# A change to a kernel

A Trainium2 kernel in Tile. Each change is traced through the code before it is run; then its result is given, and at the end why.

## The inputs

From the reference program:

~~~python
kernel_name = 'mk_adj_preln_d2_adj_512_4bbcff'
def setup_inputs(seed: int = 0):
    np.random.seed(seed)
    _w = jnp.asarray
    def _rec_inputs():
        import jax
        import jax.numpy as jnp
        _gk = jax.random.key(seed)
        x = -0.0003929 + 0.9999 * jax.random.normal(jax.random.fold_in(_gk, 1), (128, 128, 512), jnp.float32)
        _w = (1.0 + jnp.arange(128, dtype=jnp.float32)) ** -0.5
        _w = _w / _w.mean()
        _pij = jnp.clip(0.0625 * _w[:, None] * _w[None, :], 0.0, 1.0)
        _a = jax.random.uniform(jax.random.fold_in(_gk, 2), (128, 128)) < _pij
        _a = jnp.logical_or(_a, jnp.eye(128, dtype=bool))
        _af = _a.astype(jnp.float32)
        _af = _af * jax.random.uniform(jax.random.fold_in(_gk, 3), (128, 128), jnp.float32, 0.05, 1)
        adj = _af
        return x, adj
    x, adj = _rec_inputs()
    def _L0_gnn_setup():
        import jax, jax.numpy as jnp
        import numpy as np
        B, N, D, O = (8, 4096, 512, 512)
        key = jax.random.key(seed)
        k1, k2, k3, k4 = jax.random.split(key, 4)
        x = jax.random.normal(k1, (B, N, D), dtype=jnp.float32)
        adj = jax.random.uniform(k2, (N, N), dtype=jnp.float32)
        weight = jax.random.normal(k3, (D, O), dtype=jnp.float32) * 0.02
        bias = jax.random.normal(k4, (O,), dtype=jnp.float32) * 0.02
        return {'x': x, 'adj': adj, 'weight': weight, 'bias': bias}
    _L0_gnn_all = _L0_gnn_setup()
    _L0_gnn_in = {k: v for k, v in _L0_gnn_all.items() if k in ('weight', 'bias', )}
    del _L0_gnn_all
    def _L1_gnn_setup():
        import jax, jax.numpy as jnp
        import numpy as np
        B, N, D, H = (16, 1025, 512, 8)
        LN_EPS = 1e-05
        def _make_mask(key, n):
            n_proto = n - 1
            adj = jax.random.bernoulli(key, 0.03, (n_proto, n_proto)).astype(jnp.float32)
            adj = jnp.clip(adj + adj.T + jnp.eye(n_proto, dtype=jnp.float32), 0.0, 1.0)
            mask = jnp.zeros((n, n), dtype=jnp.float32)
            mask = mask.at[0, :].set(1.0).at[:, 0].set(1.0)
            mask = mask.at[1:, 1:].set(adj)
            return mask
        key = jax.random.key(seed)
        ks = jax.random.split(key, 7)
        s = 1.0 / np.sqrt(D)
        return {'x': jax.random.normal(ks[0], (B, N, D), dtype=jnp.float32), 'w_qkv': jax.random.uniform(ks[1], (D, 3 * D), dtype=jnp.float32, minval=-s, maxval=s), 'w_proj': jax.random.uniform(ks[2], (D, D), dtype=jnp.float32, minval=-s, maxval=s), 'b_proj': jnp.zeros((D,), dtype=jnp.float32), 'ln_gamma': jnp.ones((D,), dtype=jnp.float32), 'ln_beta': jnp.zeros((D,), dtype=jnp.float32), 'attn_mask': _make_mask(ks[3], N)}
    _L1_gnn_all = _L1_gnn_setup()
    _L1_gnn_in = {k: v for k, v in _L1_gnn_all.items() if k in ('w_qkv', 'w_proj', 'b_proj', 'ln_gamma', 'ln_beta', )}
    del _L1_gnn_all
    return {
        "x": x,
        "adj": adj,
        "L0_gnn_weight": _L0_gnn_in["weight"],
        "L0_gnn_bias": _L0_gnn_in["bias"],
        "L1_gnn_w_qkv": _L1_gnn_in["w_qkv"],
        "L1_gnn_w_proj": _L1_gnn_in["w_proj"],
        "L1_gnn_b_proj": _L1_gnn_in["b_proj"],
        "L1_gnn_ln_gamma": _L1_gnn_in["ln_gamma"],
        "L1_gnn_ln_beta": _L1_gnn_in["ln_beta"],
    }
~~~

## The kernel

This version passes the check below.

~~~python
import heapq
from contextlib import ExitStack
import concourse.bass as bass
import concourse.tile as tile
from concourse import mybir
from concourse.masks import make_identity
from concourse._compat import with_exitstack
F32 = mybir.dt.float32
AF = mybir.ActivationFunctionType
ALU = mybir.AluOpType
AX = mybir.AxisListType
P = 128
EPS = 1e-5
MASKED = 1e30
@with_exitstack
def kernel_body(
    ctx: ExitStack,
    tc: tile.TileContext,
    x: bass.AP,
    adj: bass.AP,
    w0: bass.AP,
    b0: bass.AP,
    w_qkv: bass.AP,
    w_proj: bass.AP,
    b_proj: bass.AP,
    gamma: bass.AP,
    beta: bass.AP,
    out: bass.AP,
):
    nc = tc.nc
    B, N, D = x.shape
    H = 8
    HD = D // H
    C = D // P
    G = 4
    Q, R = 4, 32
    F = D // 2
    assert N == P and HD * 2 == P and B % G == 0
    scale = HD ** -0.5
    const = ctx.enter_context(tc.tile_pool(name="const", bufs=1))
    work = ctx.enter_context(tc.tile_pool(name="work", bufs=2))
    stat = ctx.enter_context(tc.tile_pool(name="stat", bufs=8))
    dram = ctx.enter_context(tc.tile_pool(name="dram", bufs=3, space=bass.MemoryType.DRAM))
    psum = ctx.enter_context(tc.tile_pool(name="psum", bufs=1, space=bass.MemoryType.PSUM))
    ctx.enter_context(tc.manual_schedule())
    X, H0, YT, X1, X1D, H1, H1T, WQ, QKT, V, S, PT, OT, O, X1B, LEFT0, LEFT1, LEFT2 = ({} for _ in range(18))
    def load(i):
        X[i] = work.tile([P, D], F32, name="x", bufs=6)
        nc.sync.dma_start(out=X[i], in_=x[i])
    for i in range(2):
        load(i)
    adj_sb = const.tile([P, P], F32)
    nc.sync.dma_start(out=adj_sb, in_=adj)
    w0_sb = const.tile([P, 7, 2, F], F32)
    wp_sb = const.tile([P, 7, 2, F], F32)
    b0_b = const.tile([P, D], F32)
    bp_b = const.tile([P, D], F32)
    gamma_b = const.tile([P, D], F32)
    beta_b = const.tile([P, D], F32)
    def block(w, row, col):
        return w[row * F:(row + 1) * F, col:col + F].rearrange("(c p) o -> p c o", p=P)
    def load_square(w_sb, w):
        for k, row, col in ((0, 0, 0), (4, 0, F), (5, 1, 0), (3, 1, F)):
            nc.sync.dma_start(out=w_sb[:, k], in_=block(w, row, col))
    def broadcast(t, src):
        nc.sync.dma_start(out=t, in_=src.partition_broadcast(P))
    def combine(eng, b11, b12, b21, b22, t1, t2, t3, t4):
        eng.tensor_tensor(t1, b12, b11, op=ALU.subtract)
        eng.tensor_tensor(t2, b22, t1, op=ALU.subtract)
        eng.tensor_tensor(t3, b22, b12, op=ALU.subtract)
        eng.tensor_tensor(t4, b21, t2, op=ALU.subtract)
    def combine_square(eng, w):
        combine(eng, w[:, 0], w[:, 4], w[:, 5], w[:, 3], w[:, 1], w[:, 2], w[:, 4], w[:, 6])
    load_square(w0_sb, w0)
    for i in range(2, 4):
        load(i)
    broadcast(b0_b, b0)
    KINDS = range(3)
    def qkv_block(kind, row, col):
        return block(w_qkv, row, 2 * D + col * F if kind == 2 else col * D + kind * F)
    SUMS = {(kind, k): dram.tile([P, 2, F], F32, name=f"wt{kind}{k}", bufs=1) for kind in KINDS for k in (1, 2, 4, 6)}
    def combine_qkv(t, kind):
        bs, ts = ([work.tile([P, 2, 2, F], F32, name=n, bufs=1) for n in names] for names in (("sx", "pT"), ("s", "e")))
        bs, ts = ([t_[:, n] for t_ in ts_ for n in range(2)] for ts_ in (bs, ts))
        for n, b in enumerate(bs):
            nc.sync.dma_start(out=b, in_=qkv_block(kind, n // 2, n % 2))
        def sums():
            combine(nc.vector, *bs, *ts)
            for k, t_ in zip((1, 2, 4, 6), ts):
                nc.sync.dma_start(out=SUMS[kind, k], in_=t_)
        put(t, sums)
    def fetch(g, kind, k):
        t = WQ[g, kind, k] = work.tile([P, 2, F], F32, name="wq", bufs=5)
        plain = {0: (0, 0), 3: (1, 1), 5: (1, 0)}
        nc.sync.dma_start(out=t, in_=qkv_block(kind, *plain[k]) if k in plain else SUMS[kind, k])
    ident = const.tile([P, P], F32)
    make_identity(nc, ident)
    minus_half = const.tile([P, 1], F32)
    nc.vector.memset(minus_half, -0.5)
    adjT = const.tile([P, P], F32)
    maskb = const.tile([P, P], F32)
    def turn_adj():
        pa = psum.tile([P, P], F32, tag="at", name="pa", bufs=2)
        nc.tensor.transpose(pa, adj_sb, ident)
        nc.scalar.copy(adjT, pa)
    def make_mask():
        edge = const.tile([P, P], F32)
        some = const.tile([P, 1], F32)
        nc.vector.tensor_scalar(edge, adj_sb, 0.0, None, op0=ALU.not_equal)
        nc.vector.tensor_reduce(some, edge, AX.X, ALU.max)
        nc.vector.reciprocal(some, some)
        nc.vector.tensor_scalar(some, some, 0.0, None, op0=ALU.mult)
        nc.vector.tensor_scalar(edge, edge, 1.0, MASKED, op0=ALU.subtract, op1=ALU.mult)
        nc.vector.tensor_scalar(maskb, edge, some, None, op0=ALU.add)
    def stats_of(src):
        st = stat.tile([P, nc.vector.BN_STATS_DIM], F32, name="st")
        nc.vector.bn_stats(st, src)
        mv = stat.tile([P, nc.vector.BN_AGGR_DIM], F32, name="mv")
        nc.vector.bn_aggr(mv, st)
        ve = stat.tile([P, 1], F32, name="ve")
        nc.vector.tensor_scalar(ve, mv[:, 1:2], EPS, None, op0=ALU.add)
        rs = stat.tile([P, 1], F32, name="rs")
        nc.gpsimd.tensor_tensor(rs, ve, minus_half, op=ALU.pow)
        return mv[:, 0:1], rs
    def relu_norm(dst, src, mean, rs):
        shift = stat.tile([P, 1], F32, name="shift")
        nc.vector.tensor_scalar(shift, mean, rs, -1.0, op0=ALU.mult, op1=ALU.mult)
        nc.scalar.activation(dst, src, AF.Relu, bias=shift, scale=rs)
    def exchange(t, dst, src):
        w = src.shape[2]
        d = dram.tile([P, Q, w], F32, name=f"d{w}")
        nc.sync.dma_start(out=d, in_=src)
        put(t + 3, exchange_back, dst, d)
    def exchange_back(dst, d):
        for q in range(Q):
            nc.sync.dma_start(out=dst[q * R:(q + 1) * R, :, :],
                              in_=d[:, q, :].rearrange("(n r) w -> r n w", n=Q))
    def left_factors(t, gap, a11, a12, a21, a22, name):
        s1, s2, s3, s4 = (work.tile(list(a11.shape), F32, name=f"{name}{k}", bufs=1) for k in range(4))
        def combine(k, *a):
            put(t + k * gap, lambda: nc.gpsimd.tensor_tensor(*a[:3], op=a[3]))
        combine(0, s1, a21, a22, ALU.add)
        combine(1, s2, s1, a11, ALU.subtract)
        combine(2, s4, a12, s2, ALU.subtract)
        combine(3, s3, a11, a21, ALU.subtract)
        return a11, s1, s2, s4, s3, a12, a22
    PLAN = (("x", "start", 0), ("y", "start", 3), ("x", "start", 1), ("y", "add", 1), ("x", "add", 3),
            ("z", "add", 0), ("x", "start", 2))
    def seven(tags, product, start, results, after):
        banks = {}
        for k, (b, how, n) in enumerate(PLAN):
            t = yield
            first = k in (0, 1, 5)
            if first:
                banks[b] = psum.tile([P, 2, F], F32, tag=tags[b], name=f"p{tags[b]}", bufs=2 if b == "z" else 1)
            product(k, banks[b], first, k in (3, 5, 6))
            if how == "start":
                put(t + after, start, n, banks[b])
            else:
                put(t + after, add, results[n], banks[b])
    def add(c, p):
        nc.vector.tensor_tensor(c, p.rearrange("p a f -> p (a f)")[:, :c.shape[1]] if len(c.shape) == 2 else p, c,
                                op=ALU.add)
    def norm0(i, t):
        x_ = X[i]
        h0 = H0[i] = work.tile([P, D], F32, name="h0", bufs=2)
        mv, rs = stats_of(x_)
        put(t + 3.5, relu_norm, h0, x_, mv, rs)
        put(t + 5, lambda: nc.gpsimd.tensor_tensor(x_, x_, b0_b, op=ALU.add))
    def mix(i, t):
        p = psum.tile([P, C, P], F32, tag="at", name="pmix", bufs=2)
        for c in range(C):
            nc.tensor.matmul(p[:, c, :], lhsT=H0[i][:, c * P:(c + 1) * P], rhs=adjT, start=True, stop=True)
        del H0[i]
        if i % 2 == 0:
            YT[i // 2] = work.tile([P, C, 2, P], F32, name="yT")
        put(t + 1, nc.scalar.copy, YT[i // 2][:, :, i % 2, :], p)
    def pair_left(j, t, src, left, name):
        y = src.pop(j)
        left[j] = left_factors(t, 1.7, y[:, 0:2, 0, :], y[:, 2:4, 0, :], y[:, 0:2, 1, :], y[:, 2:4, 1, :], name)
    def pair_chain(left, w_sb, tiles, addend):
        def product(k, p, first, last):
            for c in range(2):
                nc.tensor.matmul(p[:, 0, :], lhsT=left[k][:, c, :], rhs=w_sb[:, k, c, :], start=first and c == 0,
                                 stop=last and c == 1, skip_group_check=True)
        results = [t[:, n * F:(n + 1) * F] for t in tiles for n in range(2)]
        def start(n, p):
            nc.vector.tensor_tensor(results[n], p[:, 0, :], addend[n // 2][:, n % 2 * F:(n % 2 + 1) * F], op=ALU.add)
        return seven({"x": "d0", "y": "d1", "z": "z"}, product, start, results, 1.0)
    def layer0(j):
        for b in (2 * j, 2 * j + 1):
            X1[b] = work.tile([P, D], F32, name="x1", bufs=3)
        return pair_chain(LEFT0.pop(j), w0_sb, (X1[2 * j], X1[2 * j + 1]), (X.pop(2 * j), X.pop(2 * j + 1)))
    def norm1(i, t):
        put(t + 3.5, norm1_out, i, t + 3.5, *stats_of(X1[i]))
    def norm1_out(i, t, mean, rs):
        h1 = work.tile([P, Q, C, R], F32, name="h1")
        relu_norm(h1.rearrange("p q c r -> p c q r"), X1[i].rearrange("p (c q r) -> p c q r", c=C, q=Q),
                  mean, rs)
        H1[i] = work.tile([P, Q, C * R], F32, name="h1x")
        exchange(t + 1.5, H1[i], h1.rearrange("p q c r -> p q (c r)"))
        nc.gpsimd.tensor_tensor(X1[i], X1[i], beta_b, op=ALU.add)
        X1D[i] = dram.tile([P, D], F32, name="x1d", bufs=16)
        nc.sync.dma_start(out=X1D[i], in_=X1.pop(i))
    def flip(i):
        g, j = divmod(i, G)
        if j == 0:
            H1T[g] = work.tile([P, C, G, P], F32, name="h1T")
        nc.vector.transpose(H1T[g][:, :, j, :].rearrange("p c (q r) -> p q c r", q=Q),
                            H1.pop(i).rearrange("p q (c r) -> p q c r", c=C))
    def group_left(g, t):
        h = H1T.pop(g)
        LEFT1[g] = left_factors(t, 2.8, h[:, 0:2, 0:2, :], h[:, 2:4, 0:2, :], h[:, 0:2, 2:4, :], h[:, 2:4, 2:4, :], "hsum")
    def qkv(g, kind):
        if kind == 0:
            QKT[g] = [work.tile([P, 2 * C, 2, P], F32, name="qkT", bufs=3) for _ in range(2)]
        if kind == 2:
            V[g] = [work.tile([P, 2, D], F32, name="v", bufs=3) for _ in range(2)]
            results = [t[:, :, n * F:(n + 1) * F] for t in V[g] for n in range(2)]
        else:
            results = [t[:, n * C + 2 * kind:n * C + 2 * kind + 2].rearrange("p m b n -> p m (b n)")
                       for t in QKT[g] for n in range(2)]
        def product(k, p, first, last):
            left, w = LEFT1[g][k], WQ.pop((g, kind, k))
            for half in range(2):
                for c in range(2):
                    if kind == 2:
                        lhsT, rhs = left[:, c, half, :], w[:, c, :]
                    else:
                        lhsT, rhs = w[:, c, half * P:(half + 1) * P], left[:, c].rearrange("p b n -> p (b n)")
                    nc.tensor.matmul(p[:, half, :], lhsT=lhsT, rhs=rhs, start=first and half == 0 and c == 0,
                                     stop=last and c == 1, skip_group_check=True)
        def start(n, p):
            nc.scalar.copy(results[n], p)
        odd = (3 * g + kind) % 2
        return seven({"x": f"c{odd}", "y": f"c{1 - odd}", "z": "z"}, product, start, results, 1.9)
    def scores(i, t):
        g, j = divmod(i, G)
        qk = QKT[g][j // 2]
        ps = [psum.tile([P, C, P], F32, tag="at", name=f"ps{e}", bufs=2) for e in range(2)]
        for c in range(C):
            for e in range(2):
                r = slice(e * HD, (e + 1) * HD)
                nc.tensor.matmul(ps[e][:, c, :], lhsT=qk[r, c, j % 2, :], rhs=qk[r, C + c, j % 2, :],
                                 start=True, stop=True)
        put(t + 1.2, softmax_mask, i, t + 1.2, ps)
    def softmax_mask(i, t, ps):
        s = work.tile([P, 2 * C, P], F32, name="s", bufs=1)
        m4 = maskb.unsqueeze(1).to_broadcast([P, C, P])
        for e in range(2):
            nc.vector.tensor_tensor(s[:, e * C:(e + 1) * C, :], ps[e], m4, op=ALU.add)
        mx = stat.tile([P, H], F32, name="mx")
        nc.vector.tensor_reduce(mx, s, AX.X, ALU.max)
        nc.vector.tensor_scalar(mx, mx, -scale, None, op0=ALU.mult)
        put(t + 3, softmax_exp, i, t + 3, s, mx)
    def softmax_exp(i, t, s, shift):
        e = work.tile([P, Q, H, R], F32, name="e", bufs=1)
        sm = stat.tile([P, H], F32, name="sm")
        def exps(heads):
            for h in heads:
                nc.scalar.activation(e[:, :, h, :], s[:, h, :].rearrange("p (q r) -> p q r", q=Q), AF.Exp,
                                     bias=shift[:, h:h + 1], scale=scale, accum_out=sm[:, h:h + 1])
        exps(range(H // 2))
        put(t + 2, exps, range(H // 2, H))
        put(t + 4.2, softmax_divide, i, t + 4.2, e, sm)
    def softmax_divide(i, t, e, sm):
        nc.vector.reciprocal(sm, sm)
        nc.gpsimd.tensor_tensor(e, e, sm.unsqueeze(1).unsqueeze(3).to_broadcast([P, Q, H, R]), op=ALU.mult)
        S[i] = work.tile([P, Q, H * R], F32, name="sx", bufs=1)
        exchange(t + 2, S[i], e.rearrange("p q h r -> p q (h r)"))
    def flip_probs(i):
        PT[i] = work.tile([P, 2 * C, P], F32, name="pT", bufs=1)
        nc.vector.transpose(PT[i].rearrange("p h (q r) -> p q h r", q=Q),
                            S.pop(i).rearrange("p q (h r) -> p q h r", h=H))
    def attend(i, t):
        v = V[i // G][i % G // 2][:, i % 2, :]
        p = psum.tile([P, C, P], F32, tag="at", name="po", bufs=2)
        for c in range(C):
            for e in range(2):
                h = (2 * c + e) * HD
                nc.tensor.matmul(p[e * HD:(e + 1) * HD, c, :], lhsT=v[:, h:h + HD],
                                 rhs=PT[i][:, e * C + c, :], start=True, stop=True)
        del PT[i]
        if i % 2 == 0:
            OT[i // 2] = work.tile([P, C, 2, P], F32, name="oT")
        put(t + 1.2, nc.scalar.copy, OT[i // 2][:, :, i % 2, :], p)
    def project(j):
        for b in (2 * j, 2 * j + 1):
            O[b] = work.tile([P, D], F32, name="o", bufs=3)
        return pair_chain(LEFT2.pop(j), wp_sb, (O[2 * j], O[2 * j + 1]), (bp_b, bp_b))
    def reload(i):
        X1B[i] = work.tile([P, D], F32, name="x1b", bufs=2)
        nc.sync.dma_start(out=X1B[i], in_=X1D.pop(i))
    def finish(i, t):
        o = O.pop(i)
        mean, rs = stats_of(o)
        t_ = work.tile([P, D], F32, name="t", bufs=2)
        nc.vector.scalar_tensor_tensor(t_, o, mean, gamma_b, op0=ALU.subtract, op1=ALU.mult)
        nc.gpsimd.tensor_tensor(o, o, X1B.pop(i), op=ALU.add)
        put(t + 6, finish_out, i, t_, rs, o)
    def finish_out(i, t_, rs, o):
        nc.vector.scalar_tensor_tensor(t_, t_, rs, o, op0=ALU.mult, op1=ALU.add)
        nc.sync.dma_start(out=out[i], in_=t_)
    SLOT, FILL, DRAIN = 18.2, 7.0, 10.0
    BEGIN, END = -3, B - 3
    later, count = [], [0]
    def put(t, f, *a):
        count[0] += 1
        heapq.heappush(later, (t, count[0], f, a))
    def when(i, part):
        n = SLOT if BEGIN <= i < END else FILL if i < BEGIN else DRAIN
        s = (i * SLOT if BEGIN <= i <= END else BEGIN * SLOT + (i - BEGIN) * FILL if i < BEGIN
             else END * SLOT + (i - END) * DRAIN)
        return s + part * n
    def at(i, part, f, n, top=B, timed=True):
        if 0 <= n < top:
            t = when(i, part)
            put(t, f, n, *((t,) if timed else ()))
    def run(make, times):
        c = []
        def step(t, k):
            if k == 0:
                c.append(make())
                next(c[0])
            try:
                c[0].send(t)
            except StopIteration:
                pass
        for k, t in enumerate(times):
            put(t, step, t, k)
    PAIR = (0.155, 0.30, 0.40, 0.54, 0.685, 0.79, 0.935)
    for i in range(-11, B + 4):
        at(i, 0.0, load, i + 13, timed=False)
        at(i, 0.0, scores, i)
        at(i, 0.35, mix, i + 10)
        at(i, 0.45, flip_probs, i - 1, timed=False)
        at(i, 0.52, norm0, i + 11)
        at(i, 0.735, attend, i - 1)
        if i % 2 == 0:
            j = (i + 8) // 2
            if 0 <= j < B // 2:
                put(when(i - 1, 0.35) + 2, pair_left, j, when(i - 1, 0.35) + 2, YT, LEFT0, "ysum")
                run(lambda j=j: layer0(j), [when(i, p) for p in PAIR])
                at(i, 0.97, norm1, 2 * j)
                at(i + 1, 0.3, norm1, 2 * j + 1)
            for b in (i + 6, i + 7):
                at(i, 0.57 + 0.05 * (b % 2), flip, b, timed=False)
        else:
            j = (i - 3) // 2
            if 0 <= j < B // 2:
                put(when(i - 1, 0.735) + 2, pair_left, j, when(i - 1, 0.735) + 2, OT, LEFT2, "osum")
                run(lambda j=j: project(j), [when(i, p) for p in PAIR])
                at(i, 0.5, reload, 2 * j, timed=False)
                at(i, 0.8, reload, 2 * j + 1, timed=False)
                at(i, 0.97, finish, 2 * j)
                at(i + 1, 0.3, finish, 2 * j + 1)
    steps = []
    for g in range(B // G):
        i = g * G - 3
        put(when(i - 1, 0.72), group_left, g, when(i - 1, 0.72))
        times = [when(i + n, p) for n in range(G) for p in (0.06, 0.205, 0.445, 0.59, 0.84) + ((0.97,) if n == 3 else ())]
        for kind in KINDS:
            run(lambda g=g, kind=kind: qkv(g, kind), times[7 * kind:7 * kind + 7])
        steps += [(t, g, n // 7, n % 7) for n, t in enumerate(times)]
    for n, (t, *a) in enumerate(steps):
        put(steps[n - 4][0] + 0.1 if n >= 4 else t - 10, fetch, *a)
    put(when(-10, 0.3), combine_square, nc.vector, w0_sb)
    put(when(-10, 0.2), turn_adj)
    put(when(-8, 0.9), make_mask)
    for kind, t in enumerate((when(-9, 0.2), when(-4, 0.0), when(-2, 0.1))):
        put(t, combine_qkv, t + 7, kind)
    put(when(-6, 0.5), load_square, wp_sb, w_proj)
    for t, src in ((beta_b, beta), (bp_b, b_proj), (gamma_b, gamma)):
        put(when(-8, 0.5), broadcast, t, src)
    put(when(-1, 0.5), combine_square, nc.gpsimd, wp_sb)
    while later:
        t, _, f, a = heapq.heappop(later)
        f(*a)
_INS = ["x", "adj", "L0_gnn_weight", "L0_gnn_bias", "L1_gnn_w_qkv", "L1_gnn_w_proj", "L1_gnn_b_proj",
        "L1_gnn_ln_gamma", "L1_gnn_ln_beta"]
_OUTS = [((128, 128, 512), "float32")]
def kernel(**inputs):
    import numpy as _np
    import concourse.bacc as _bacc
    import concourse.tile as _tile
    from concourse import mybir as _mybir
    from concourse.bass_utils import run_bass_kernel_spmd as _run
    nc = _bacc.Bacc("TRN2", target_bir_lowering=False, num_devices=1)
    arrays, args = {}, []
    for name in _INS:
        a = _np.ascontiguousarray(inputs[name])
        arrays[f"in_{name}_dram"] = a
        args.append(nc.dram_tensor(f"in_{name}_dram", a.shape, _mybir.dt.from_np(a.dtype), kind="ExternalInput").ap())
    for i, (shape, dtype) in enumerate(_OUTS):
        dt = _mybir.dt.from_np(_np.dtype(dtype))
        args.append(nc.dram_tensor(f"out_{i}_dram", shape, dt, kind="ExternalOutput").ap())
    with _tile.TileContext(nc) as tc:
        kernel_body(tc, *args)
    r = _run(nc, [arrays], core_ids=[0])
    got = tuple(r.results[0][f"out_{i}_dram"] for i in range(len(_OUTS)))
    return got[0]
~~~

## The check

Each version is built for the chip and then run in the instruction-level simulator with its race detector on. The run must end, and the outputs must be finite and agree with the reference within bounds. A version can fail by a data race, a semaphore race, a deadlock, NaN or inf, wrong values, a read of memory that it has not written, or a refusal by the build. The simulator fills memory that was never written with NaN and refuses most reads of bytes that still belong to an earlier tile. Tile gives a tile its slot at its first write; tiles of one tag take their slots in the order in which the code first writes them, while other ready work may be reordered; a deadlock over slots is found when the kernel is built.

## Change 1, to the kernel above

~~~diff
--- before.py
+++ after.py
@@ -80,7 +80,8 @@
         return block(w_qkv, row, 2 * D + col * F if kind == 2 else col * D + kind * F)
     SUMS = {(kind, k): dram.tile([P, 2, F], F32, name=f"wt{kind}{k}", bufs=1) for kind in KINDS for k in (1, 2, 4, 6)}
     def combine_qkv(t, kind):
-        bs, ts = ([work.tile([P, 2, 2, F], F32, name=n, bufs=1) for n in names] for names in (("sx", "pT"), ("s", "e")))
+        bs, ts = ([work.tile([P, 2, 2, F], F32, name=n, bufs=bufs) for n, bufs in names]
+                  for names in ((("sx", 1), ("pT", 2)), (("s", 2), ("e", 1))))
         bs, ts = ([t_[:, n] for t_ in ts_ for n in range(2)] for ts_ in (bs, ts))
         for n, b in enumerate(bs):
             nc.sync.dma_start(out=b, in_=qkv_block(kind, n // 2, n % 2))
@@ -95,12 +96,12 @@
         nc.sync.dma_start(out=t, in_=qkv_block(kind, *plain[k]) if k in plain else SUMS[kind, k])
     ident = const.tile([P, P], F32)
     make_identity(nc, ident)
-    minus_half = const.tile([P, 1], F32)
+    minus_half = const.tile([P, 2], F32)
     nc.vector.memset(minus_half, -0.5)
     adjT = const.tile([P, P], F32)
     maskb = const.tile([P, P], F32)
     def turn_adj():
-        pa = psum.tile([P, P], F32, tag="at", name="pa", bufs=2)
+        pa = psum.tile([P, P], F32, tag="at", name="pa", bufs=4)
         nc.tensor.transpose(pa, adj_sb, ident)
         nc.scalar.copy(adjT, pa)
     def make_mask():
@@ -112,25 +113,25 @@
         nc.vector.tensor_scalar(some, some, 0.0, None, op0=ALU.mult)
         nc.vector.tensor_scalar(edge, edge, 1.0, MASKED, op0=ALU.subtract, op1=ALU.mult)
         nc.vector.tensor_scalar(maskb, edge, some, None, op0=ALU.add)
-    def stats_of(src):
-        st = stat.tile([P, nc.vector.BN_STATS_DIM], F32, name="st")
-        nc.vector.bn_stats(st, src)
-        mv = stat.tile([P, nc.vector.BN_AGGR_DIM], F32, name="mv")
-        nc.vector.bn_aggr(mv, st)
-        ve = stat.tile([P, 1], F32, name="ve")
-        nc.vector.tensor_scalar(ve, mv[:, 1:2], EPS, None, op0=ALU.add)
-        rs = stat.tile([P, 1], F32, name="rs")
+    def stats_of(pair):
+        mv = stat.tile([P, 2, nc.vector.BN_AGGR_DIM], F32, name="mv")
+        for n, src in enumerate(pair):
+            st = stat.tile([P, nc.vector.BN_STATS_DIM], F32, name="st")
+            nc.vector.bn_stats(st, src)
+            nc.vector.bn_aggr(mv[:, n], st)
+        ve = stat.tile([P, 2], F32, name="ve")
+        nc.vector.tensor_scalar(ve, mv[:, :, 1], EPS, None, op0=ALU.add)
+        rs = stat.tile([P, 2], F32, name="rs")
         nc.gpsimd.tensor_tensor(rs, ve, minus_half, op=ALU.pow)
-        return mv[:, 0:1], rs
-    def relu_norm(dst, src, mean, rs):
-        shift = stat.tile([P, 1], F32, name="shift")
-        nc.vector.tensor_scalar(shift, mean, rs, -1.0, op0=ALU.mult, op1=ALU.mult)
-        nc.scalar.activation(dst, src, AF.Relu, bias=shift, scale=rs)
+        shift = stat.tile([P, 2], F32, name="shift")
+        def shifts():
+            nc.vector.scalar_tensor_tensor(shift, mv[:, :, 0], -1.0, rs, op0=ALU.mult, op1=ALU.mult)
+        return shifts, [dict(bias=shift[:, n:n + 1], scale=rs[:, n:n + 1]) for n in range(2)]
     def exchange(t, dst, src):
         w = src.shape[2]
         d = dram.tile([P, Q, w], F32, name=f"d{w}")
         nc.sync.dma_start(out=d, in_=src)
-        put(t + 3, exchange_back, dst, d)
+        put(t, exchange_back, dst, d)
     def exchange_back(dst, d):
         for q in range(Q):
             nc.sync.dma_start(out=dst[q * R:(q + 1) * R, :, :],
@@ -152,23 +153,30 @@
             t = yield
             first = k in (0, 1, 5)
             if first:
-                banks[b] = psum.tile([P, 2, F], F32, tag=tags[b], name=f"p{tags[b]}", bufs=2 if b == "z" else 1)
+                banks[b] = psum.tile([P, 2, F], F32, tag=tags[b], name="pz" if b == "z" else f"p{tags[b]}",
+                                      bufs=4 if b == "z" else 1)
             product(k, banks[b], first, k in (3, 5, 6))
             if how == "start":
-                put(t + after, start, n, banks[b])
+                put(t + after[k], start, n, banks[b])
             else:
-                put(t + after, add, results[n], banks[b])
+                put(t + after[k], add, results[n], banks[b])
     def add(c, p):
         nc.vector.tensor_tensor(c, p.rearrange("p a f -> p (a f)")[:, :c.shape[1]] if len(c.shape) == 2 else p, c,
                                 op=ALU.add)
-    def norm0(i, t):
-        x_ = X[i]
-        h0 = H0[i] = work.tile([P, D], F32, name="h0", bufs=2)
-        mv, rs = stats_of(x_)
-        put(t + 3.5, relu_norm, h0, x_, mv, rs)
-        put(t + 5, lambda: nc.gpsimd.tensor_tensor(x_, x_, b0_b, op=ALU.add))
+    def norm0(j, t):
+        pair = 2 * j, 2 * j + 1
+        shifts, args = stats_of([X[i] for i in pair])
+        put(t + 3, shifts)
+        def relu(i, arg):
+            h0 = H0[i] = work.tile([P, D], F32, name="h0", bufs=2)
+            nc.scalar.activation(h0, X[i], AF.Relu, **arg)
+        def bias(x_):
+            nc.gpsimd.tensor_tensor(x_, x_, b0_b, op=ALU.add)
+        for i, arg in zip(pair, args):
+            put(h0_at(i), relu, i, arg)
+            put(h0_at(i) + 2, bias, X[i])
     def mix(i, t):
-        p = psum.tile([P, C, P], F32, tag="at", name="pmix", bufs=2)
+        p = psum.tile([P, C, P], F32, tag="at", name="pmix", bufs=4)
         for c in range(C):
             nc.tensor.matmul(p[:, c, :], lhsT=H0[i][:, c * P:(c + 1) * P], rhs=adjT, start=True, stop=True)
         del H0[i]
@@ -178,7 +186,7 @@
     def pair_left(j, t, src, left, name):
         y = src.pop(j)
         left[j] = left_factors(t, 1.7, y[:, 0:2, 0, :], y[:, 2:4, 0, :], y[:, 0:2, 1, :], y[:, 2:4, 1, :], name)
-    def pair_chain(left, w_sb, tiles, addend):
+    def pair_chain(left, w_sb, tiles, addend, x, y):
         def product(k, p, first, last):
             for c in range(2):
                 nc.tensor.matmul(p[:, 0, :], lhsT=left[k][:, c, :], rhs=w_sb[:, k, c, :], start=first and c == 0,
@@ -186,21 +194,28 @@
         results = [t[:, n * F:(n + 1) * F] for t in tiles for n in range(2)]
         def start(n, p):
             nc.vector.tensor_tensor(results[n], p[:, 0, :], addend[n // 2][:, n % 2 * F:(n % 2 + 1) * F], op=ALU.add)
-        return seven({"x": "d0", "y": "d1", "z": "z"}, product, start, results, 1.0)
+        return seven({"x": x, "y": y, "z": "at"}, product, start, results, [1.0] * 7)
     def layer0(j):
         for b in (2 * j, 2 * j + 1):
             X1[b] = work.tile([P, D], F32, name="x1", bufs=3)
-        return pair_chain(LEFT0.pop(j), w0_sb, (X1[2 * j], X1[2 * j + 1]), (X.pop(2 * j), X.pop(2 * j + 1)))
-    def norm1(i, t):
-        put(t + 3.5, norm1_out, i, t + 3.5, *stats_of(X1[i]))
-    def norm1_out(i, t, mean, rs):
+        return pair_chain(LEFT0.pop(j), w0_sb, (X1[2 * j], X1[2 * j + 1]), (X.pop(2 * j), X.pop(2 * j + 1)),
+                          "d0", "d1")
+    def norm1(j, t):
+        pair = 2 * j, 2 * j + 1
+        shifts, args = stats_of([X1[i] for i in pair])
+        put(t + 3, shifts)
+        for n, (i, arg) in enumerate(zip(pair, args)):
+            put(t + 3 + n, norm1_out, i, t + 3 + n, arg)
+    def norm1_out(i, t, arg):
         h1 = work.tile([P, Q, C, R], F32, name="h1")
-        relu_norm(h1.rearrange("p q c r -> p c q r"), X1[i].rearrange("p (c q r) -> p c q r", c=C, q=Q),
-                  mean, rs)
+        nc.scalar.activation(h1.rearrange("p q c r -> p c q r"), X1[i].rearrange("p (c q r) -> p c q r", c=C, q=Q),
+                             AF.Relu, **arg)
         H1[i] = work.tile([P, Q, C * R], F32, name="h1x")
-        exchange(t + 1.5, H1[i], h1.rearrange("p q c r -> p q (c r)"))
+        exchange(t + 4.5, H1[i], h1.rearrange("p q c r -> p q (c r)"))
+        put(t + 1.5, keep_x1, i)
+    def keep_x1(i):
         nc.gpsimd.tensor_tensor(X1[i], X1[i], beta_b, op=ALU.add)
-        X1D[i] = dram.tile([P, D], F32, name="x1d", bufs=16)
+        X1D[i] = dram.tile([P, D], F32, name="x1d", bufs=20)
         nc.sync.dma_start(out=X1D[i], in_=X1.pop(i))
     def flip(i):
         g, j = divmod(i, G)
@@ -233,26 +248,31 @@
         def start(n, p):
             nc.scalar.copy(results[n], p)
         odd = (3 * g + kind) % 2
-        return seven({"x": f"c{odd}", "y": f"c{1 - odd}", "z": "z"}, product, start, results, 1.9)
+        after = [1.9] * 7
+        if kind == 2:
+            after[1] = 6.2
+        return seven({"x": f"c{odd}", "y": f"c{1 - odd}", "z": "at"}, product, start, results, after)
     def scores(i, t):
         g, j = divmod(i, G)
         qk = QKT[g][j // 2]
-        ps = [psum.tile([P, C, P], F32, tag="at", name=f"ps{e}", bufs=2) for e in range(2)]
+        ps = [psum.tile([P, C, P], F32, tag="at", name=f"ps{e}", bufs=4) for e in range(2)]
         for c in range(C):
             for e in range(2):
                 r = slice(e * HD, (e + 1) * HD)
                 nc.tensor.matmul(ps[e][:, c, :], lhsT=qk[r, c, j % 2, :], rhs=qk[r, C + c, j % 2, :],
                                  start=True, stop=True)
-        put(t + 1.2, softmax_mask, i, t + 1.2, ps)
-    def softmax_mask(i, t, ps):
-        s = work.tile([P, 2 * C, P], F32, name="s", bufs=1)
+        put(t + 1, softmax_mask, i, ps)
+    def softmax_mask(i, ps):
+        s = work.tile([P, 2 * C, P], F32, name="s", bufs=2)
         m4 = maskb.unsqueeze(1).to_broadcast([P, C, P])
         for e in range(2):
             nc.vector.tensor_tensor(s[:, e * C:(e + 1) * C, :], ps[e], m4, op=ALU.add)
+        put(softmax_at(i), softmax_max, i, softmax_at(i), s)
+    def softmax_max(i, t, s):
         mx = stat.tile([P, H], F32, name="mx")
         nc.vector.tensor_reduce(mx, s, AX.X, ALU.max)
         nc.vector.tensor_scalar(mx, mx, -scale, None, op0=ALU.mult)
-        put(t + 3, softmax_exp, i, t + 3, s, mx)
+        put(t + 1.4, softmax_exp, i, t + 1.4, s, mx)
     def softmax_exp(i, t, s, shift):
         e = work.tile([P, Q, H, R], F32, name="e", bufs=1)
         sm = stat.tile([P, H], F32, name="sm")
@@ -267,14 +287,14 @@
         nc.vector.reciprocal(sm, sm)
         nc.gpsimd.tensor_tensor(e, e, sm.unsqueeze(1).unsqueeze(3).to_broadcast([P, Q, H, R]), op=ALU.mult)
         S[i] = work.tile([P, Q, H * R], F32, name="sx", bufs=1)
-        exchange(t + 2, S[i], e.rearrange("p q h r -> p q (h r)"))
+        exchange(max(t + 5, read_at(i)), S[i], e.rearrange("p q h r -> p q (h r)"))
     def flip_probs(i):
-        PT[i] = work.tile([P, 2 * C, P], F32, name="pT", bufs=1)
+        PT[i] = work.tile([P, 2 * C, P], F32, name="pT", bufs=2)
         nc.vector.transpose(PT[i].rearrange("p h (q r) -> p q h r", q=Q),
                             S.pop(i).rearrange("p q (h r) -> p q h r", h=H))
     def attend(i, t):
         v = V[i // G][i % G // 2][:, i % 2, :]
-        p = psum.tile([P, C, P], F32, tag="at", name="po", bufs=2)
+        p = psum.tile([P, C, P], F32, tag="at", name="po", bufs=4)
         for c in range(C):
             for e in range(2):
                 h = (2 * c + e) * HD
@@ -287,35 +307,35 @@
     def project(j):
         for b in (2 * j, 2 * j + 1):
             O[b] = work.tile([P, D], F32, name="o", bufs=3)
-        return pair_chain(LEFT2.pop(j), wp_sb, (O[2 * j], O[2 * j + 1]), (bp_b, bp_b))
+        return pair_chain(LEFT2.pop(j), wp_sb, (O[2 * j], O[2 * j + 1]), (bp_b, bp_b), "d1", "d0")
     def reload(i):
         X1B[i] = work.tile([P, D], F32, name="x1b", bufs=2)
         nc.sync.dma_start(out=X1B[i], in_=X1D.pop(i))
-    def finish(i, t):
-        o = O.pop(i)
-        mean, rs = stats_of(o)
-        t_ = work.tile([P, D], F32, name="t", bufs=2)
-        nc.vector.scalar_tensor_tensor(t_, o, mean, gamma_b, op0=ALU.subtract, op1=ALU.mult)
-        nc.gpsimd.tensor_tensor(o, o, X1B.pop(i), op=ALU.add)
-        put(t + 6, finish_out, i, t_, rs, o)
-    def finish_out(i, t_, rs, o):
-        nc.vector.scalar_tensor_tensor(t_, t_, rs, o, op0=ALU.mult, op1=ALU.add)
-        nc.sync.dma_start(out=out[i], in_=t_)
-    SLOT, FILL, DRAIN = 18.2, 7.0, 10.0
-    BEGIN, END = -3, B - 3
+    def finish(j, t):
+        pair = 2 * j, 2 * j + 1
+        shifts, args = stats_of([O[i] for i in pair])
+        put(t + 3, shifts)
+        for n, (i, arg) in enumerate(zip(pair, args)):
+            put(t + 1 + 3 * n, lambda i=i: nc.gpsimd.tensor_tensor(X1B[i], X1B[i], O[i], op=ALU.add))
+            put(t + 3 + 3 * n, finish_out, i, t + 3 + 3 * n, arg)
+    def finish_out(i, t, arg):
+        n = work.tile([P, D], F32, name="t", bufs=2)
+        nc.scalar.activation(n, O.pop(i), AF.Identity, **arg)
+        put(t + 1.5, lambda: nc.gpsimd.tensor_tensor(n, n, gamma_b, op=ALU.mult))
+        put(t + 3, finish_last, i, n, X1B.pop(i))
+    def finish_last(i, n, x1):
+        nc.gpsimd.tensor_tensor(n, n, x1, op=ALU.add)
+        nc.sync.dma_start(out=out[i], in_=n)
+    SLOT, FILL = 17.8, 7.0
+    BEGIN, LAST = -3, B - G
     later, count = [], [0]
     def put(t, f, *a):
         count[0] += 1
         heapq.heappush(later, (t, count[0], f, a))
-    def when(i, part):
-        n = SLOT if BEGIN <= i < END else FILL if i < BEGIN else DRAIN
-        s = (i * SLOT if BEGIN <= i <= END else BEGIN * SLOT + (i - BEGIN) * FILL if i < BEGIN
-             else END * SLOT + (i - END) * DRAIN)
-        return s + part * n
-    def at(i, part, f, n, top=B, timed=True):
-        if 0 <= n < top:
-            t = when(i, part)
-            put(t, f, n, *((t,) if timed else ()))
+    def when(i, us):
+        if i < BEGIN:
+            return BEGIN * SLOT + (i - BEGIN + us / SLOT) * FILL
+        return i * SLOT + us
     def run(make, times):
         c = []
         def step(t, k):
@@ -328,51 +348,84 @@
                 pass
         for k, t in enumerate(times):
             put(t, step, t, k)
-    PAIR = (0.155, 0.30, 0.40, 0.54, 0.685, 0.79, 0.935)
-    for i in range(-11, B + 4):
-        at(i, 0.0, load, i + 13, timed=False)
-        at(i, 0.0, scores, i)
-        at(i, 0.35, mix, i + 10)
-        at(i, 0.45, flip_probs, i - 1, timed=False)
-        at(i, 0.52, norm0, i + 11)
-        at(i, 0.735, attend, i - 1)
-        if i % 2 == 0:
-            j = (i + 8) // 2
-            if 0 <= j < B // 2:
-                put(when(i - 1, 0.35) + 2, pair_left, j, when(i - 1, 0.35) + 2, YT, LEFT0, "ysum")
-                run(lambda j=j: layer0(j), [when(i, p) for p in PAIR])
-                at(i, 0.97, norm1, 2 * j)
-                at(i + 1, 0.3, norm1, 2 * j + 1)
-            for b in (i + 6, i + 7):
-                at(i, 0.57 + 0.05 * (b % 2), flip, b, timed=False)
+    def scores_at(i):
+        if i < LAST:
+            return when(i - i % 2, 2 + i % 2)
+        return when(LAST, 2) + (i - LAST) * 8.5
+    def softmax_at(i):
+        if i < LAST and i % 2:
+            return when(i, 0.5)
+        return scores_at(i) + 3
+    def h0_at(i):
+        return when(i - 11 - i % 2, 13.2 if i % 2 else 12)
+    def read_at(i):
+        return when(i + 1, 9) if i < LAST and i % 2 else 0
+    def flip_at(i):
+        if i < LAST:
+            return when(i + 1, 15) if i % 2 else when(i + 2, 7.4)
+        return scores_at(i) + 20.5
+    def attend_at(i):
+        if i < LAST:
+            return when(min(i - i % 2 + 4, LAST + 1), i % 2)
+        return scores_at(i) + 22
+    def stage(t, f, n, *a, bound=B):
+        if 0 <= n < bound:
+            put(t, f, n, *a)
+    PAIR = ((5.6, 8.2, 10.8, 12.5, 15.0, 15.9, 18.5), (3.2, 5.8, 8.4, 10.1, 12.7, 13.5, 16.1))
+    GROUP = (3.9, 6.5, 9.05, 13.3, 16.75), (1.5, 4.1, 6.7, 11.0, 14.4)
+    for i in range(-11, B):
+        stage(when(i, 0), load, i + 13)
+        t = when(i, (11.6, 9.2)[i % 2])
+        stage(t, mix, i + 10, t)
+        if i % 2:
+            stage(t - 4, norm0, (i + 11) // 2, t - 4, bound=B // 2)
+        if i >= 0:
+            put(scores_at(i), scores, i, scores_at(i))
+            put(flip_at(i), flip_probs, i)
+            put(attend_at(i), attend, i, attend_at(i))
+    idle = when(LAST, 13)
+    for j in range(B // 2):
+        a, b = 2 * j, 2 * j + 1
+        i = a - 8
+        t = when(i - 1, 12)
+        put(t, pair_left, j, t, YT, LEFT0, "ysum")
+        run(lambda j=j: layer0(j), [when(i, p) for p in PAIR[0]])
+        put(when(i + 1, 2.2), norm1, j, when(i + 1, 2.2))
+        put(when(i + 2, 7.5), flip, a)
+        put(when(i + 2, 9), flip, b)
+        i = a + 5
+        t = attend_at(b) + 2
+        put(t, pair_left, j, t, OT, LEFT2, "osum")
+        if i < LAST:
+            times = [when(i, p) for p in PAIR[1]]
+            end = when(i + 1, 9.5)
         else:
-            j = (i - 3) // 2
-            if 0 <= j < B // 2:
-                put(when(i - 1, 0.735) + 2, pair_left, j, when(i - 1, 0.735) + 2, OT, LEFT2, "osum")
-                run(lambda j=j: project(j), [when(i, p) for p in PAIR])
-                at(i, 0.5, reload, 2 * j, timed=False)
-                at(i, 0.8, reload, 2 * j + 1, timed=False)
-                at(i, 0.97, finish, 2 * j)
-                at(i + 1, 0.3, finish, 2 * j + 1)
+            times = [max(t, idle) + 1 + k * 1.4 for k in range(7)]
+            idle = times[6] + 1
+            end = times[6] + 2
+        run(lambda j=j: project(j), times)
+        put(end - 7, reload, a)
+        put(end - 4, reload, b)
+        put(end, finish, j, end)
     steps = []
     for g in range(B // G):
         i = g * G - 3
-        put(when(i - 1, 0.72), group_left, g, when(i - 1, 0.72))
-        times = [when(i + n, p) for n in range(G) for p in (0.06, 0.205, 0.445, 0.59, 0.84) + ((0.97,) if n == 3 else ())]
+        put(when(i - 1, 13), group_left, g, when(i - 1, 13))
+        times = sorted(when(i + n, p) for n in range(G) for p in GROUP[(i + n) % 2] + ((13.1,) if n == 0 else ()))
         for kind in KINDS:
             run(lambda g=g, kind=kind: qkv(g, kind), times[7 * kind:7 * kind + 7])
         steps += [(t, g, n // 7, n % 7) for n, t in enumerate(times)]
     for n, (t, *a) in enumerate(steps):
         put(steps[n - 4][0] + 0.1 if n >= 4 else t - 10, fetch, *a)
-    put(when(-10, 0.3), combine_square, nc.vector, w0_sb)
-    put(when(-10, 0.2), turn_adj)
-    put(when(-8, 0.9), make_mask)
-    for kind, t in enumerate((when(-9, 0.2), when(-4, 0.0), when(-2, 0.1))):
+    put(when(-10, 5), combine_square, nc.vector, w0_sb)
+    put(when(-10, 4), turn_adj)
+    put(when(-8, 16), make_mask)
+    for kind, t in enumerate((when(-9, 4), when(-4, 0), when(-2, 2))):
         put(t, combine_qkv, t + 7, kind)
-    put(when(-6, 0.5), load_square, wp_sb, w_proj)
+    put(when(-6, 9), load_square, wp_sb, w_proj)
     for t, src in ((beta_b, beta), (bp_b, b_proj), (gamma_b, gamma)):
-        put(when(-8, 0.5), broadcast, t, src)
-    put(when(-1, 0.5), combine_square, nc.gpsimd, wp_sb)
+        put(when(-8, 9), broadcast, t, src)
+    put(when(-1, 9), combine_square, nc.gpsimd, wp_sb)
     while later:
         t, _, f, a = heapq.heappop(later)
         f(*a)
~~~

### Trace

1. Hunks in order.
 - `combine_qkv`: tags pT and s get 2 slots each.
 - `minus_half`: becomes [P,2].
 - PSUM tag "at": 4 buffers. It now also serves z, in place of the z tag.
 - `stats_of`: takes a pair; mv is [P,2,2], ve/rs/shift are [P,2].
 - `exchange`: the read-back is put at t, and callers pass the later t.
 - `seven`: `after` is a list per step.
 - `norm0`, `norm1`, `finish`: work on a pair. `finish` uses `AF.Identity` and gpsimd. x1d gets 20 buffers.
 - `pair_chain`: bank tags become arguments.
 - softmax: split into mask and max.
 - Timetable: `when(i, us)`, `PAIR`, `GROUP` and the `*_at` functions are rewritten.

2. PSUM. Tags at(4) + d0 + d1 + c0 + c1 = 8 banks of 2 KiB, and [P,4,128] F32 or [P,2,256] F32 is one bank. The total is exactly 8, as the Trainium skill's PSUM page gives.

3. SBUF, bytes per partition.
 - const: 2×14336 + 4×2048 + 5×512 + 2×32 = 39488.
 - work: x 12288, sx 4096, pT 8192, s 8192, e 4096, wq 10240, ysum 4096, osum 4096, hsum 8192, h0 4096, yT 8192, x1 6144, h1 4096, h1x 4096, h1T 16384, qkT 24576, v 12288, oT 8192, o 6144, x1b 4096, t 4096: 165888.
 - stat: 7 tags × 8 × 32 = 1792.
 - Sum: 207168. The SBUF page gives about 208 KiB usable (212992), so it fits.

4. New operands.
 - `mv[:, :, 0]` is a [P,2] step-2 SBUF view, and `scalar_tensor_tensor` computes (mean·−1)·rs, the old shift.
 - `bias=shift[:, n:n + 1], scale=rs[:, n:n + 1]` are [P,1] pointers, which ACTIVATE takes.
 - Every gpsimd operand is in SBUF.
 - `finish` gives (o·rs − mean·rs)·gamma + (x1 + o), the old formula. `shifts` is put at t+3 before `finish_out` at t+3, so the counter keeps it first.

5. norm0/mix order. For images 2j and 2j+1, stats are at when(2j−11, 9.2)−4 and shifts come 3 later. Relus are at us 12 and 13.2 of slot 2j−11, mixes at (2j−10, 11.6) and (2j−9, 9.2). The next h0 write is at (2j−9, 12), after both mixes, so two slots suffice. In the fill, for j=0, the shift is at 3.62−4+3 = 2.62 and the relu at 12/17.8·7 = 4.72 past the slot start; in order.

6. Fill scaling deserves its own check: `when` multiplies us by 7/17.8 for i < −3, while offsets such as `put(t + 1, ...)` and `t + after[k]` are not scaled. YT of pair 0: the second mix is at when(−9, 9.2) = −91.78, its copy at −90.78, `pair_left` at when(−9, 12) = −90.68. The margin is 0.1 and the order right. The sums are at −90.68, −88.98, −87.28 and −85.58; products k=1..4 run at −85.18, −84.15, −83.48 and −82.50. Each sum precedes its product.

7. layer0 to norm1: is every part of X1 written before `stats_of([X1[i] for i in pair])`?
 - Results of pair j: 0 and 1 are X1[2j]; 2 and 3 are the halves of X1[2j+1]. `PLAN` ends with `("x", "start", 2)`, so the first half of X1[2j+1] has one writer: the start put at times[6] + 1.0.
 - Steady: times[6] is (2j−8, 18.5), so that write is at 19.5. norm1 is at when(2j−7, 2.2), that is 17.8 + 2.2 = 20.0. The write comes first by 0.5.
 - j=0, i=−8: times[6] = −53.4 + (−5 + 18.5/17.8)·7 = −81.12, so the write is put at −80.12. norm1 is at −53.4 + (−4 + 2.2/17.8)·7 = −80.53.
 - The heap pops norm1 first, by 0.41. It calls `nc.vector.bn_stats(st, src)` at once over all 512 columns of X1[1].

8. Does anything else fill those 256 columns, or hold the read back? X1[1] got its slot from start n=3 (k=1, when(−8, 8.2)+1 = −84.18), which writes columns 256–511 only; k=4 adds to that same half. Columns 0–255 have no earlier writer in program order. Tile derives the dependency from the accesses in the order written, so the later start n=2 is ordered after the read and cannot feed it. X1[1] is the second x1 tile of three slots, so those bytes have never been written by any tile.

9. Was this order present before? There norm1 of image 2j stood at 0.97·7 = 6.79 past slot −8, and its last add at 0.79·7 + 1 = 6.53. Image 2j+1 was normed in the next slot at 0.3·7, after 0.935·7 + 1 = 7.55 of slot −8. Joining both images into one norm1 made the early one wait on k=6, and in the fill the joint time is too early. Pair j=1 (i=−6) has the same gap. For j=2 (i=−4) the write is at −52.12 and norm1 at −51.2, in order.

10. Remaining places, for an earlier build failure.
 - sx has one slot. The even read-back is at (2j, 15.6), its flip at (2j+2, 7.4); the odd read-back is not before (2j+2, 9), its flip at (2j+2, 15); the next even read-back is at 15.6. The order holds.
 - pT: flips at (2j+2, 7.4) and (2j+2, 15), attends at (2j+4, 0) and (2j+4, 1), next flip at (2j+4, 7.4). Two slots suffice.
 - x: image 2j is released at (2j−8, 11.8) and 2j+1 at (2j−8, 19.5); the loads six images later come at (2j−7, 0) and (2j−6, 0). Both are in order.

11. `after[1] = 6.2` for kind 2: does the copy of bank y precede k=3, which accumulates there? Kind 2's k=1 is step 15 at (i+2, 14.4), so the copy is at (i+3, 2.8). k=3 is step 17 at (i+3, 6.5). It precedes.

12. Weighing. No slot cycle or space fault shows in the places traced. The one certain fault is step 7: on every schedule the bn_stats for image 1 reads half a tile that nothing has written. The bytes are fresh; the primary event is the unwritten read. Forecast: the run fails at the first norm1 of the fill by reading never-written memory.

Verdict before the run: it reads memory that it has not written, or goes out of bounds (chance of passing: 4 in 100).

### Result

The version deadlocked.

~~~text
DeadlockException: Deadlock detected!
Tile o_22399 (needed by I-22414, InstTensorTensor from kernel.py::196) is waiting for a slot of tag 'o' (without tag= or offset=, a tile's tag is its name) of pool 'work' (bufs=3); all of that tag's slots are held by o_22255, o_22256, o_22398.
If the tiles on a line above must be live at the same time, raise bufs= for their tag or give some of them another tag.
  line 450, in kernel: with _tile.TileContext(nc) as tc:
~~~

## Trying a fix

The message says that o_22399, written at line 196, likely `start` of `pair_chain`, needs a fourth slot of `o`; o_22255, o_22256 and o_22398 hold all three. Counted from when(124, 0), pair 60 has `end` 24.4, so its `shifts` and first `finish_out` come at 27.4. Pair 61 starts at 24.4 and writes its second `o` at 26.8, ahead of them on VectorE. The drain formula `end = times[6] + 2` sets this off. A repair needs a fourth `o` slot; delaying the chains would undo the packed drain. The two `x1b` slots slip likewise: reloads at 27.8 and 30.8 precede the releases at 30.4 and 33.4. Moving both reloads 3 later costs no space. Step 7's early `norm1` remains and must follow `times[6] + 1`.

~~~diff
--- before.py
+++ after.py
@@ -307,5 +307,5 @@
     def project(j):
         for b in (2 * j, 2 * j + 1):
-            O[b] = work.tile([P, D], F32, name="o", bufs=3)
+            O[b] = work.tile([P, D], F32, name="o", bufs=4)
         return pair_chain(LEFT2.pop(j), wp_sb, (O[2 * j], O[2 * j + 1]), (bp_b, bp_b), "d1", "d0")
     def reload(i):
@@ -391,5 +391,6 @@
         put(t, pair_left, j, t, YT, LEFT0, "ysum")
         run(lambda j=j: layer0(j), [when(i, p) for p in PAIR[0]])
-        put(when(i + 1, 2.2), norm1, j, when(i + 1, 2.2))
+        t = max(when(i + 1, 2.2), when(i, PAIR[0][6]) + 1.1)
+        put(t, norm1, j, t)
         put(when(i + 2, 7.5), flip, a)
         put(when(i + 2, 9), flip, b)
@@ -405,6 +406,6 @@
             end = times[6] + 2
         run(lambda j=j: project(j), times)
-        put(end - 7, reload, a)
-        put(end - 4, reload, b)
+        put(end - 4, reload, a)
+        put(end - 1, reload, b)
         put(end, finish, j, end)
     steps = []
~~~

Four `o` slots hold two adjacent pairs, and SBUF rises from 207168 to 209216 bytes, below about 208 KiB. The drain reloads of pair 61 move to 30.8 and 33.8, after their releases. In the fill, `norm1` of pair 0 moves to -80.02, after the write at -80.12; its read-backs at -72.52 and -71.52 still precede the flips at -71.45 and -70.86. The remaining risk is a narrow ordering fault elsewhere that the deadlock hid. Chance of passing: 85 in 100.

The patched version passed the check.

The run confirms that the patched version builds and passes; it was not run on a chip. The patch cures the slot fault, and no run tested its hunks singly. "A repair needs a fourth `o` slot" is false: with `+ 1.7` for `+ 1` in the tail's `times`, each old pair's `shifts` comes before the next pair's second first write, by 0.1 at the tightest, and three slots serve on this count (not run). Starting pair 61 alone 0.7 later would not do: its `shifts` would come at 38.5, behind pair 62's second first write at 37.9. The `x1b` slots do not "slip likewise": a waiting reload on `nc.sync` does not hold back the gpsimd add that frees its slot. That hunk orders more than needed and gives up reload lead.

## Why change 1 failed

A tile's first write waits until a slot of its tag is free, and an old tile's slot is free only after its last access. If each engine keeps the written order, as under this kernel's `tc.manual_schedule()`, and for every tile that holds a slot of the tag that access needs work written behind the waiting instruction on the same engine, none of them can go. Here that work is `shifts` on `nc.vector`, behind the waiting `start`. The rule comes from Tile's slot allocation together with the written order that `tc.manual_schedule()` keeps.

The older kernel kept three slots safe: in its drain slots the last `finish_out` came at 19 after the pair's slot start, the next pair's first write at 22.55.

On a chip. The build stops while the instructions are being ordered, so no program exists and nothing reaches a chip.

The trace in hindsight. Step 12 went wrong in calling step 7 "The one certain fault" when it had found no slot cycle only "in the places traced". Step 10 ran slots for sx, pT and x, but no step ran `o`, which step 3 only counted in bytes. The tail branch, `times = [max(t, idle) + 1 + k * 1.4 for k in range(7)]` with `idle = times[6] + 1`, was never evaluated. With `end = times[6] + 2` and `put(t + 3, shifts)`, pair 61's second first write lands at times[6] + 4.4 of pair 60, and pair 60's `shifts` at times[6] + 5.

Step 7's arithmetic holds on recount (−80.53 against −80.12), so an early norm1 stands in the failing version. The build stopped before any run could show it (not run). The patched version moves it to no earlier than `when(i, PAIR[0][6]) + 1.1`, after the write at +1.0. Step 12's "fails at the first norm1" is false as the first event.

To carry over. When a timetable is rewritten and per-image finishes are joined into pairs, evaluate the special tail branch with numbers for each tag: find the first write that has to wait for a slot, here the second one of the new pair, and place the last reader of the old tile, and all the work it depends on, against it. A write that waits is no fault in itself; it deadlocks only where the release needs work that is held behind it.
